# A change to a kernel

A Trainium2 kernel in Tile for eight cores. Each change is traced through the code before it is run; then its result is given, and at the end why.

## The inputs

From the reference program:

~~~python
kernel_name = 'mk_xattn_ffn_d1_seqx_r4_6b7252'
~~~

The reference program's inputs, by name, type and shape, before any split over the cores:

~~~text
x: bfloat16 [2, 512, 1024]
ctx_4096: bfloat16 [2, 1024, 1024]
L0_xattn_x1_scale: bfloat16 [1]
L0_xattn_x1_zp: bfloat16 [1]
L0_xattn_x2_scale: bfloat16 [1]
L0_xattn_x2_zp: bfloat16 [1]
L0_ffn_gate_w: bfloat16 [8, 1024]
L0_ffn_base_w: bfloat16 [1024, 1024]
L0_ffn_base_b: bfloat16 [1024]
L0_ffn_lora_A: bfloat16 [8, 16, 1024]
L0_ffn_lora_B: bfloat16 [8, 1024, 16]
~~~

## The kernel

This version passes the check below.

~~~python
from concourse import bass, mybir
from concourse.libnrt import PhysicalAddress, get_dma_mask_from_physical, logical_to_physical_core_id
from concourse.masks import make_identity
F32 = mybir.dt.float32
BF16 = mybir.dt.bfloat16
F16 = mybir.dt.float16
ALU = mybir.AluOpType
AF = mybir.ActivationFunctionType
ET = mybir.EngineType
P = 128
D = 1024
E = 8
R = 16
EPS = 1e-5
OFF = 1024.0
HALF = 512
Q = 256
AG = R + 1
QR = 32
CQ = (1, 0, 2, 3)
def input_shard_spec():
    return {
        "x": ("core_a", ("core_b", "hbm"), None),
        "ctx_4096": ("core_a", None, None),
        "L0_ffn_lora_B": (None, ("core_a", "core_b", "hbm"), None),
        "L0_ffn_lora_A": (("core_a", "core_b", "hbm"), None, None),
        "L0_ffn_gate_w": (("core_a", "core_b", "hbm"), None),
    }
def _phys(logical, arm):
    return logical_to_physical_core_id(logical % 128, arm.node_id_4, trn_type="TRN2")
def kernel(tc, ins, outs):
    nc = tc.nc
    out = outs[0][:, :, :].flatten_outer_dims()
    x = ins["x"][:, :, :].flatten_outer_dims()
    ctx = ins["ctx_4096"][:, :, :].flatten_outer_dims()
    W = ins["L0_ffn_base_w"][:, :]
    Bv = ins["L0_ffn_base_b"]
    A = ins["L0_ffn_lora_A"][:, :, :]
    LB, G = ins["L0_ffn_lora_B"][:, :, :], ins["L0_ffn_gate_w"][:, :]
    sc = [ins[f"L0_xattn_{n}"] for n in ("x1_scale", "x2_scale", "x2_zp", "x1_zp")]
    v, s, g, pe, sy = nc.vector, nc.scalar, nc.gpsimd, nc.tensor, nc.sync
    with (
        tc.sbuf_pool(name="const", bufs=1) as cp,
        tc.sbuf_pool(name="work", bufs=1) as wp,
        tc.psum_pool(name="pst", bufs=3) as pst,
        tc.psum_pool(name="psm", bufs=1) as psm,
    ):
        def col(nm, n=1, dt=F32):
            return cp.tile([P, n], dt, name=nm)
        eva = wp.tile([P, 8, 9, AG + 1], BF16, name="eva")
        ev = [wp.tile([P, 8, 8, QR], BF16, name=f"ev{q}") for q in range(4)]
        BT = wp.tile([P, 8, 1, P], BF16, name="BT")
        res = [wp.tile([P, 8, Q], BF16, name=f"res{q}") for q in range(4)]
        mine = [wp.tile([P, Q], BF16, name=f"mine{q}") for q in range(4)]
        srow = cp.tile([1, 4], BF16, name="srow")
        idh = cp.tile([P, P], F16, name="idh")
        W2 = 2 * QR
        wa = wp.tile([W2 + AG, D], BF16, name="wa")
        def load_scal(eng, i):
            eng.dma_start(srow[:, i : i + 1], sc[i][:].rearrange("(a b) -> a b", b=1))
        with tc.manual_schedule():
            for i in (0, 3):
                load_scal(g, i)
            g.dma_start(wa[W2 + R :, :], G)
            zt = cp.tile([P, HALF], BF16, name="zt")
            v.memset(zt[:], 0.0)
            bvt = wp.tile([P, D], BF16, name="bvt")
            v.memset(bvt[:], 0.0)
            g.dma_start(bvt[0:1], Bv[:].rearrange("(a b) -> a b", a=1))
            make_identity(nc, idh[:])
        with (
            tc.manual_schedule(),
            tc.collective(
                replica_groups=[list(range(8))],
                shared_outs=[t[:] for t in [eva, BT] + ev + res],
                sems=14,
            ) as cc,
        ):
            nhalf = col("nhalf")
            v.memset(nhalf[:], -0.5)
            R2 = cp.tile([P, P], BF16, name="R2")
            v.memset(R2[:], 0.0)
            ws = wp.tile([P, D], BF16, name="ws")
            v.memset(ws[2 * QR :], 0.0)
            onesm = cp.tile([P, P], BF16, name="onesm")
            v.memset(onesm[:], 1.0)
            sha = wp.tile([P, 9, QR + AG + 1], BF16, name="sha")
            v.memset(sha[:, :, QR + AG :], 0.0)
            xt = wp.tile([P, D], BF16, name="xt")
            cv = ctx.rearrange("(h p j) n -> p h j n", h=2, j=4)
            ct = [wp.tile([P, 2, D], BF16, name=f"ct{c}") for c in range(4)]
            lbt = wp.tile([P, E, R], BF16, name="lbt")
            def load_ctx(lo, hi):
                c, n = lo // 2048, hi - lo
                sy.dma_start(
                    ct[c][:].rearrange("p j n -> p (j n)")[:, lo % 2048 : lo % 2048 + n],
                    cv[:, c // 2].rearrange("p j n -> p (j n)")[:, lo % 4096 : lo % 4096 + n],
                )
            Wv = W.rearrange("(q r i) d -> q r i d", q=4, i=QR)
            def load_w(eng, dst, pair):
                pid = eng.partition_id()
                eng.dma_start(dst, Wv[pair : pair + 2, bass.ds(pid, 1)].rearrange("q r i d -> q (r i) d"))
            for h in range(2):
                sy.dma_start(xt[:, h * HALF : (h + 1) * HALF], x[:, h * HALF : (h + 1) * HALF])
            load_ctx(0, 1408)
            load_scal(sy, 1)
            load_scal(sy, 2)
            load_ctx(1408, 2048)
            load_ctx(2 * D, 3 * D)
            sy.dma_start(wa[W2 : W2 + R, :], A.rearrange("e r d -> (e r) d"))
            for j in range(3, 8):
                load_ctx(j * D, (j + 1) * D)
            warm = col("warm")
            s.activation(warm[:], zt[:, 0:1], AF.Sigmoid)
            onesc = col("onesc", 1, F16)
            v.memset(onesc[:], 1.0)
            onesr = cp.tile([1, P], BF16, name="onesr")
            v.memset(onesr[:], 1.0)
            wmean = cp.tile([P, 8, QR], BF16, name="wmean")
            v.memset(wmean[:], 0.0)
            v.memset(wa[0:1, 0:Q], 0.0)
            load_w(s, wa[0:W2], 0)
            sy.dma_start(lbt[:], LB.rearrange("e p r -> p e r"))
            load_w(sy, ws[0:W2], 2)
            idb = cp.tile([P, P], BF16, name="idb")
            dummy = psm.tile([P, HALF], F32, name="o1")
            def keep_warm(n):
                for _ in range(n):
                    pe.matmul(dummy[:], zt[:, 0:P], zt[:], start=True, stop=True)
            smt = psm.tile([P, HALF], F32, name="sm")
            scal = psm.tile([P, 8], F32, name="o0")
            keep_warm(7)
            pe.matmul(scal[:, 0:3], onesr[:], srow[:, 0:3], start=True, stop=True)
            st1 = cp.tile([P, 2, 6], F32, name="st1")
            for h in range(2):
                v.bn_stats(st1[:, h, :], xt[:, h * HALF : (h + 1) * HALF])
            mv1 = col("mv1", 2)
            v.bn_aggr(mv1[:], st1[:])
            rs = col("rs", 2)
            zo = col("zo", 2)
            sv = col("sv")
            rs1, z1o, rs2, z2o = rs[:, 0:1], zo[:, 0:1], rs[:, 1:2], zo[:, 1:2]
            rstd1 = col("rstd1")
            ve1 = col("ve1")
            nm1 = col("nm1")
            v.tensor_scalar(ve1[:], mv1[:, 1:2], EPS, None, op0=ALU.add)
            g.tensor_tensor(rstd1[:], ve1[:], nhalf[:], op=ALU.pow)
            v.reciprocal(rs[:], scal[:, 0:2])
            v.tensor_scalar(z2o, scal[:, 2:3], OFF, None, op0=ALU.add)
            v.tensor_copy(sv[:], scal[:, 0:1])
            keep_warm(1)
            v.tensor_scalar(nm1[:], mv1[:, 0:1], -1.0, None, op0=ALU.mult)
            rcs, cs0, hif, ff, cs = (col(nm) for nm in ("rcs", "cs0", "hif", "ff", "cs"))
            hib = col("hib", 1, BF16)
            L = cp.tile([P, P], BF16, name="L")
            v.tensor_mul(rcs[:], rs1, rs2)
            v.tensor_mul(cs0[:], sv[:], scal[:, 1:2])
            pe.matmul(smt[:, 0:1], onesr[:], srow[:, 3:4], start=True, stop=True)
            keep_warm(1)
            v.tensor_copy(hib[:], rcs[:])
            nz1 = col("nz1")
            q2 = [wp.tile([P, 2, D], F16, name=f"q2_{c}") for c in range(4)]
            def p1(eng, b, lo=0, hi=D):
                o_, i_ = q2[b // 2][:, b % 2, lo:hi], ct[b // 2][:, b % 2, lo:hi]
                if eng is s:
                    s.activation(o_, i_, AF.Identity, scale=rs2, bias=z2o)
                else:
                    eng.tensor_scalar(o_, i_, rs2, z2o, op0=ALU.mult, op1=ALU.add)
            y = [psm.tile([P, HALF], F32, name=f"y{h}") for h in range(2)]
            q1 = wp.tile([P, D], F16, name="q1")
            q1T = wp.tile([P, 2, 4, P], F16, name="q1T")
            def p2(b, lo=0, hi=D):
                o_ = q2[b // 2][:, b % 2, lo:hi]
                v.tensor_scalar(o_, o_, OFF, OFF + 255.0, op0=ALU.max, op1=ALU.min)
            def mm1(b, hs=(0, 1)):
                for h in hs:
                    pe.matmul(
                        y[h][:],
                        q1T[:, b // 4, b % 4, :],
                        q2[b // 2][:, b % 2, h * HALF : (h + 1) * HALF],
                        start=False,
                        stop=b == 7,
                    )
            a1 = col("a1")
            v.tensor_mul(a1[:], rstd1[:], rs1)
            v.tensor_scalar(z1o, smt[:, 0:1], OFF, None, op0=ALU.add)
            v.tensor_copy(hif[:], hib[:])
            nb1 = col("nb1")
            v.tensor_scalar(nb1[:], nm1[:], a1[:], z1o, op0=ALU.mult, op1=ALU.add)
            v.tensor_copy(idb[:], idh[:])
            p1(s, 0)
            p1(g, 1)
            shw = wp.tile([P, 3, 8, QR], BF16, name="shw")
            tpa = pst.tile([P, 8, W2 + AG + 1], BF16, name="tp")
            for k in range(8):
                pe.transpose(tpa[:, k, 0 : W2 + AG], wa[:, k * P : (k + 1) * P], idb[0 : W2 + AG, 0 : W2 + AG])
            lg = smt[:, P : P + E * R].rearrange("p (e r) -> p e r", r=R)
            rsum = scal[:, 4:5]
            wsum = smt[:, 272 : 272 + QR + AG]
            tpq = [pst.tile([P, 4, P], F16, name="tp") for _ in range(2)]
            def quant(eng, h):
                sl = slice(h * HALF, (h + 1) * HALF)
                eng.tensor_scalar(q1[:, sl], xt[:, sl], a1[:], nb1[:], op0=ALU.mult, op1=ALU.add)
            def clamp(h):
                sl = slice(h * HALF, (h + 1) * HALF)
                v.tensor_scalar(q1[:, sl], q1[:, sl], OFF, OFF + 255.0, op0=ALU.max, op1=ALU.min)
                for j in range(4):
                    pe.transpose(tpq[h][:, j, :], q1[:, bass.ds(h * HALF + j, P, step=4)], idh[:])
            quant(v, 0)
            v.tensor_mul(ff[:], cs0[:], hif[:])
            quant(g, 1)
            clamp(0)
            v.tensor_scalar(L[:], idb[:], hif[:], None, op0=ALU.mult)
            for h in range(2):
                sl = slice(h * HALF, (h + 1) * HALF)
                pe.matmul(y[h][:], L[:], xt[:, sl], start=True, stop=False)
            p1(g, 3)
            p1(s, 2, 0, HALF)
            s.copy(sha[:, 0:8, 0 : QR + AG], tpa[:, :, QR : W2 + AG])
            p1(s, 2, HALF, D)
            p2(0)
            def put_q1T(lo, hi):
                v.tensor_scalar(q1T[:, 0, lo:hi], tpq[0][:, lo:hi], z1o, ff[:], op0=ALU.subtract, op1=ALU.mult)
            v.scalar_tensor_tensor(nz1[:], z1o, -1.0, ff[:], op0=ALU.mult, op1=ALU.mult)
            put_q1T(0, 2)
            for k in range(8):
                pe.matmul(wsum, onesm[:], sha[:, k, 0 : QR + AG], start=k == 0, stop=k == 7)
            mm1(0)
            clamp(1)
            p2(1)
            mm1(1)
            p1(s, 4, 0, HALF + Q)
            put_q1T(2, 4)
            p2(2)
            def add_rsum(lo, hi):
                for k in range(lo, hi):
                    pe.matmul(rsum, q1T[:, k // 4, k % 4, :], onesc[:], start=k == 0, stop=k == 7)
            add_rsum(0, 4)
            mm1(2)
            wdiag = cp.tile([QR, QR], F32, name="wdiag")
            wcol = cp.tile([QR, 1], F32, name="wcol")
            v.scalar_tensor_tensor(
                wdiag[:], wsum[0:QR, 0:QR], 1.0, idb[0:QR, 0:QR], op0=ALU.mult, op1=ALU.mult, accum_out=wcol[:]
            )
            p2(3)
            mm1(3)
            s.activation(q1T[:, 1], tpq[1][:], AF.Identity, scale=ff[:], bias=nz1[:])
            s.copy(sha[:, 8, QR : QR + AG], wsum[:, QR:])
            v.tensor_copy(sha[0:QR, 8, QR + AG :], wcol[:])
            p1(g, 4, HALF + Q, D)
            def send(i, dst, src):
                return cc.remote_dma_broadcast_einops(
                    dst, src, remote_sem=cc.sems[i], repeat="R p k q -> S p R k q", local_sem=cc.sems[3]
                )
            p1(g, 5, HALF, D)
            p1(g, 6, HALF, D)
            inc = send(0, eva[:], sha[:, :, QR:])
            p1(g, 7, HALF + Q, D)
            p2(4)
            mm1(4)
            p1(v, 5, 0, HALF)
            add_rsum(4, 8)
            p1(s, 6, 0, HALF)
            for h in (1, 0):
                p2(5, h * HALF, (h + 1) * HALF)
                mm1(5, (h,))
            v.reciprocal(cs[:], hif[:])
            p1(v, 7, 0, HALF)
            p1(s, 7, HALF, HALF + Q)
            s.copy(shw[:, 0], tpa[:, :, 0:QR])
            ecs = col("ecs")
            s.activation(R2[0:1], onesr[:], AF.Identity, scale=hif[0:1])
            s.activation(ecs[:], hif[:], AF.Square, scale=EPS**0.5)
            for h in range(2):
                p2(6, h * HALF, (h + 1) * HALF)
                mm1(6, (h,))
            sbt = cp.tile([P, 1, P], BF16, name="sbt")
            tpt = pst.tile([P, P], BF16, name="tp")
            tpw = psm.tile([P, 2, 8, QR], BF16, name="o1")
            def turn_w():
                for c in range(2):
                    for k in range(8):
                        rows = slice(c * QR, (c + 1) * QR)
                        pe.transpose(tpw[:, c, k], ws[:, k * P : (k + 1) * P], idb[:, rows])
            mrx = col("mrx")
            v.tensor_mul(mrx[:], mv1[:, 0:1], hif[:])
            nz2o = col("nz2o")
            v.tensor_scalar(nz2o[:], z2o, -1.0, None, op0=ALU.mult)
            for h in range(2):
                p2(7, h * HALF, (h + 1) * HALF)
                mm1(7, (h,))
            ctr = col("ctr")
            v.tensor_scalar(ctr[:], rsum, nz2o[:], mrx[:], op0=ALU.mult, op1=ALU.subtract)
            pe.transpose(tpt[:], lbt[:].rearrange("p e r -> p (e r)"), idb[:])
            turn_w()
            inc += send(0, ev[0][:], sha[:, 0:8, 0:QR])
            cc.wait_inc(cc.sems[0], inc, acquire=[eva[:], ev[0][:]])
            inc = send(1, ev[1][:], shw[:, 0])
            xr = wp.tile([P, D], BF16, name="xr")
            ss = col("ss", 2)
            v.tensor_scalar(xr[:, 0:HALF], y[0][:], ctr[:], None, op0=ALU.add, op1=ALU.add, accum_out=ss[:, 0:1])
            s.activation(xr[:, HALF:], y[1][:], AF.Identity, bias=ctr[:], accum_out=ss[:, 1:2])
            g.tensor_tensor(
                wmean[0:QR],
                idb[0:QR, 0:QR].unsqueeze(1).broadcast_to([QR, 8, QR]),
                eva[0:QR, :, 8, AG:].broadcast_to([QR, 8, QR]),
                op=ALU.mult,
            )
            ncz = col("ncz")
            corr = col("corr")
            v.tensor_mul(ncz[:], nz2o[:], cs[:])
            v.tensor_scalar(sbt[:, 0], tpt[:], 2.0, None, op0=ALU.mult)
            v.tensor_copy(shw[:, 1], tpw[:, 0])
            inc += send(1, BT[:], sbt[:])
            cc.wait_inc(cc.sems[1], inc, acquire=[ev[1][:], BT[:]])
            nmean = col("nmean")
            v.tensor_scalar(nmean[:], ss[:, 0:1], ss[:, 1:2], -1.0 / D, op0=ALU.add, op1=ALU.mult)
            v.tensor_mul(corr[:], rsum, ncz[:])
            junk = wp.tile([P, D], BF16, name="junk")
            vv = col("vv")
            s.activation(junk[:], xr[:], AF.Square, scale=D**-0.5, accum_out=vv[:])
            inc = send(2, ev[2][:], shw[:, 1])
            xrT = wp.tile([P, 8, P], BF16, name="xrT")
            def turn(h):
                tpx = pst.tile([P, 4, P], BF16, name="tp")
                for k in range(4):
                    pe.transpose(tpx[:, k, :], xr[:, (h * 4 + k) * P : (h * 4 + k + 1) * P], idb[:])
                v.tensor_copy(xrT[:, h * 4 : h * 4 + 4], tpx[:])
            turn(0)
            turn(1)
            dmean = cp.tile([P, P], BF16, name="dmean")
            m2 = col("m2")
            g.tensor_mul(m2[:], nmean[:], nmean[:])
            g.tensor_scalar(dmean[:], idb[:], nmean[:], 0.0, op0=ALU.mult, op1=ALU.add)
            v.tensor_copy(shw[:, 2], tpw[:, 1])
            g.tensor_scalar(m2[:], m2[:], -1.0, ecs[:], op0=ALU.mult, op1=ALU.add)
            rstd = col("rstd")
            vs = col("vs")
            g.tensor_add(vs[:], vv[:], m2[:])
            g.tensor_tensor(rstd[:], vs[:], nhalf[:], op=ALU.pow)
            def add_bias(lo, hi):
                h, sl = lo // HALF, slice(lo % HALF, (hi - 1) % HALF + 1)
                pe.matmul(y[h][:, sl], R2[:], bvt[:, lo:hi], start=False, stop=True, skip_group_check=True)
            add_bias(0, HALF)
            add_bias(HALF, HALF + Q)
            x2b = wp.tile([P, D], F32, name="x2b")
            def put_x2b(lo, hi):
                h, sl = lo // HALF, slice(lo % HALF, (hi - 1) % HALF + 1)
                s.activation(x2b[:, lo:hi], y[h][:, sl], AF.Identity, scale=cs[:], bias=corr[:])
            mbs = cp.tile([P, P], BF16, name="mbs")
            mb = psm.tile([P, P], F32, name="o1")
            cc.wait_inc(cc.sems[2], inc, acquire=[ev[2][:]])
            inc = send(7, ev[3][:, :, 0:4], shw[:, 2, 0:4])
            put_x2b(Q, HALF)
            lgg = pst.tile([P, E], F32, name="tp")
            def gates(ks):
                for k in ks:
                    pe.matmul(
                        lgg[:], dmean[:] if k == 8 else xrT[:, k, :], eva[:, :, k, R : R + 1], start=k == 0, stop=k == 7
                    )
            def lows(ks):
                for k in ks:
                    pe.matmul(
                        lg, dmean[:] if k == 8 else xrT[:, k, :], eva[:, :, k, 0:R], start=k == 0, stop=k == 7
                    )
            gates(range(4))
            lows(range(4))
            gates((8, 4, 5, 6, 7))
            lows((8, 4))
            pe.matmul(mb[:], onesm[:], dmean[:], start=True, stop=True)
            lows((5, 6, 7))
            s.copy(mbs[:], mb[:])
            o = [psm.tile([P, Q], F32, name=nm) for nm in ("o0", "o1", "y0", "y1")]
            xnT = wp.tile([P, 8, P], BF16, name="xnT")
            def mm2(q, ks=range(8)):
                for k in ks:
                    pe.matmul(o[q][:], (xnT if q else xrT)[:, k, :], ev[q][:, :, k, :], start=k == 0, stop=False)
                if not q and ks[-1] == 7:
                    pe.matmul(o[q][:], mbs[:], wmean[:], start=False, stop=False)
            top = col("top", 8)
            v.max(top[:], lgg[:])
            gl = col("gl", E)
            v.tensor_scalar(gl[:], lgg[:], 2.0, None, op0=ALU.mult)
            wm = col("wm", E)
            v.tensor_tensor(wm[:], lgg[:], top[:, 1:2].broadcast_to([P, E]), op=ALU.is_ge)
            z = col("z", E)
            v.scalar_tensor_tensor(
                z[:], gl[:], top[:, 0:1], top[:, 1:2].broadcast_to([P, E]), op0=ALU.subtract, op1=ALU.subtract
            )
            lowm = cp.tile([P, E, R], BF16, name="lowm")
            v.tensor_mul(lowm[:], lg, wm[:].unsqueeze(2).broadcast_to([P, E, R]))
            mm2(0, range(5))
            def centre(eng, lo, hi):
                eng.tensor_tensor(
                    xnT[:, lo:hi], xrT[:, lo:hi], mbs[:].unsqueeze(1).broadcast_to([P, hi - lo, P]), op=ALU.add
                )
            centre(g, 4, 8)
            centre(v, 0, 3)
            tpl = pst.tile([P, P], BF16, name="tp")
            pe.transpose(tpl[:], lowm[:].rearrange("p e r -> p (e r)"), idb[:])
            sg = cp.tile([P, E, R], F16, name="sg")
            s.activation(sg[:], z[:].unsqueeze(2).broadcast_to([P, E, R]), AF.Sigmoid, scale=rstd[:])
            lowT = cp.tile([P, P], BF16, name="lowT")
            v.tensor_copy(lowT[:], tpl[:])
            mm2(0, (5,))
            put_x2b(0, Q)
            sgT = pst.tile([P, P], F16, name="tp")
            pe.transpose(sgT[:], sg[:].rearrange("p e r -> p (e r)"), idh[:])
            mm2(0, (6, 7))
            wlT = cp.tile([P, P], BF16, name="wlT")
            v.tensor_mul(wlT[:], lowT[:], sgT[:])
            centre(v, 3, 4)
            def finish(q):
                cl = slice(CQ[q] * Q, (CQ[q] + 1) * Q)
                pe.matmul(o[q][:].rearrange("p (r d) -> p r d", r=2), wlT[:], BT[:, 2 * CQ[q] : 2 * CQ[q] + 2, 0, :], start=False, stop=True)
                v.scalar_tensor_tensor(mine[q][:], o[q][:], rstd[:], x2b[:, cl], op0=ALU.mult, op1=ALU.add)
            def sem(q, r):
                if r >= 4:
                    return cc.sems[(4, 5, 6, 0)[q]]
                if q < 2 and r == 1:
                    return cc.sems[12 + q]
                return cc.sems[8 + q]
            def target(arm):
                me = arm.logical % 8
                dst = _phys(arm.logical - me, arm)
                return me, PhysicalAddress.from_phys(dst), get_dma_mask_from_physical(arm.pa.phys, dst)
            def result(arm, q):
                me, pa, mask = target(arm)
                cc.remote_dma(
                    res[q][:, me, :],
                    mine[q][:],
                    remote_sem=sem(q, me),
                    pid=pa.pnc,
                    routing_id=pa.rid,
                    dma_engine_mask=mask,
                    local_sem=cc.sems[3],
                )
            mm2(1, (0,))
            finish(0)
            for arm in tc.SwitchCoreId([ET.Pool]):
                if arm.logical % 8:
                    result(arm, 0)
            inc += send(7, ev[3][:, :, 4:8], shw[:, 2, 4:8])
            cc.wait_inc(cc.sems[7], inc, acquire=[ev[3][:]])
            mm2(1, (1, 2, 4, 5, 6, 7, 3))
            finish(1)
            add_bias(HALF + Q, D)
            put_x2b(HALF, D)
            for q in (2, 3):
                mm2(q)
                finish(q)
            outv = out.rearrange("(r p) f -> p r f", p=P)
            sources = [sha[:], shw[:], sbt[:]] + [m[:] for m in mine]
            for arm in tc.SwitchCoreId([ET.Pool, ET.SP, ET.Activation]):
                me = arm.logical % 8
                base = arm.logical - me
                if me:
                    for q in (1, 2, 3):
                        result(arm, q)
                    cc.wait_inc(
                        cc.sems[3],
                        7 * g.remote_dma_broadcast_local_sem_inc + 4 * target(arm)[2].bit_count(),
                        acquire_for_writing=sources,
                        block_collective=True,
                    )
                else:
                    bits = [0] + [
                        get_dma_mask_from_physical(_phys(base + r, arm), arm.pa.phys).bit_count()
                        for r in range(1, 8)
                    ]
                    def store(eng, q, lo, hi):
                        src = res[q][:, lo:hi] if lo else mine[q][:].unsqueeze(1)
                        if lo:
                            cc.wait_inc(sem(q, lo), sum(bits[lo:hi]), acquire=[src])
                        eng.dma_start(outv[:, lo:hi, CQ[q] * Q : (CQ[q] + 1) * Q], src)
                    for eng, q, lo, hi in (
                        (g, 0, 0, 1),
                        (g, 0, 1, 2),
                        (g, 1, 0, 1),
                        (sy, 0, 2, 4),
                        (g, 1, 1, 2),
                        (sy, 0, 4, 8),
                        (s, 1, 2, 4),
                        (sy, 1, 4, 8),
                        (g, 2, 0, 1),
                        (g, 3, 0, 1),
                        (sy, 2, 1, 4),
                        (sy, 2, 4, 8),
                        (sy, 3, 1, 4),
                        (sy, 3, 4, 8),
                    ):
                        store(eng, q, lo, hi)
                    cc.wait_inc(
                        cc.sems[3],
                        7 * g.remote_dma_broadcast_local_sem_inc,
                        acquire_for_writing=sources[:3],
                        block_collective=True,
                    )
~~~

## The check

Each version is built for the chip and then run in the instruction-level simulator with its race detector on. The run must end, and the outputs must be finite and agree with the reference within bounds. A version can fail by a data race, a semaphore race, a deadlock, NaN or inf, wrong values, a read of memory that it has not written, or a refusal by the build. The simulator fills memory that was never written with NaN and refuses most reads of bytes that still belong to an earlier tile. Tile gives a tile its slot at its first write; tiles of one tag take their slots in the order in which the code first writes them, while other ready work may be reordered; a deadlock over slots is found when the kernel is built.

## Change 1, to the kernel above

~~~diff
--- before.py
+++ after.py
@@ -142,14 +142,14 @@
             rs1, z1o, rs2, z2o = rs[:, 0:1], zo[:, 0:1], rs[:, 1:2], zo[:, 1:2]
             rstd1 = col("rstd1")
             ve1 = col("ve1")
-            nm1 = col("nm1")
             v.tensor_scalar(ve1[:], mv1[:, 1:2], EPS, None, op0=ALU.add)
             g.tensor_tensor(rstd1[:], ve1[:], nhalf[:], op=ALU.pow)
             v.reciprocal(rs[:], scal[:, 0:2])
             v.tensor_scalar(z2o, scal[:, 2:3], OFF, None, op0=ALU.add)
             v.tensor_copy(sv[:], scal[:, 0:1])
             keep_warm(1)
-            v.tensor_scalar(nm1[:], mv1[:, 0:1], -1.0, None, op0=ALU.mult)
+            nrs = col("nrs")
+            v.scalar_tensor_tensor(nrs[:], mv1[:, 0:1], -1.0, rs1, op0=ALU.mult, op1=ALU.mult)
             rcs, cs0, hif, ff, cs = (col(nm) for nm in ("rcs", "cs0", "hif", "ff", "cs"))
             hib = col("hib", 1, BF16)
             L = cp.tile([P, P], BF16, name="L")
@@ -184,10 +184,8 @@
             a1 = col("a1")
             v.tensor_mul(a1[:], rstd1[:], rs1)
             v.tensor_scalar(z1o, smt[:, 0:1], OFF, None, op0=ALU.add)
-            v.tensor_copy(hif[:], hib[:])
             nb1 = col("nb1")
-            v.tensor_scalar(nb1[:], nm1[:], a1[:], z1o, op0=ALU.mult, op1=ALU.add)
-            v.tensor_copy(idb[:], idh[:])
+            v.scalar_tensor_tensor(nb1[:], nrs[:], rstd1[:], z1o, op0=ALU.mult, op1=ALU.add)
             p1(s, 0)
             p1(g, 1)
             shw = wp.tile([P, 3, 8, QR], BF16, name="shw")
@@ -207,6 +205,8 @@
                 for j in range(4):
                     pe.transpose(tpq[h][:, j, :], q1[:, bass.ds(h * HALF + j, P, step=4)], idh[:])
             quant(v, 0)
+            v.tensor_copy(hif[:], hib[:])
+            v.tensor_copy(idb[:], idh[:])
             v.tensor_mul(ff[:], cs0[:], hif[:])
             quant(g, 1)
             clamp(0)
~~~

### Trace

1. The diff by hunk.
 - Hunk 1 drops the column `nm1` and its negation of `mv1[:, 0:1]`. It adds `nrs` ([P, 1] F32, pool `const`), written by `v.scalar_tensor_tensor(nrs[:], mv1[:, 0:1], -1.0, rs1, ...)`.
 - Hunk 2 removes `v.tensor_copy(hif[:], hib[:])` and `v.tensor_copy(idb[:], idh[:])` from around `nb1`, and forms `nb1` from `nrs`, `rstd1` and `z1o`.
 - Hunk 3 puts the two copies back after `quant(v, 0)`.
 - No PSUM bank, semaphore or pool tag is added.

2. Hunk 1: is every operand of `nrs` written first? `mv1` comes from `v.bn_aggr(mv1[:], st1[:])`. `rs1` is `rs[:, 0:1]`, written by `v.reciprocal(rs[:], scal[:, 0:2])`, which stands three Vector instructions earlier. Both are F32 in SBUF and start at partition 0, so the two-input instruction mixes no quadrants. The only reader of `nm1` was the old `nb1` line, which is also replaced, so no name dangles. `nrs` takes the 4 bytes per partition that `nm1` gave up. This closes.

3. Hunk 2, the arithmetic. Old: `nm1 * a1 + z1o` with `a1 = rstd1 * rs1`, so -mean·rstd1·rs1 + z1o. New: `nrs * rstd1 + z1o` with nrs = -mean·rs1, so -mean·rs1·rstd1 + z1o. The value is equal up to fp32 rounding. `rstd1` is written by `g.tensor_tensor(rstd1[:], ve1[:], nhalf[:], op=ALU.pow)`; the dependency through SBUF is tracked, and `a1` already reads it on Vector. `z1o` is written one line before. `a1` is still formed for `quant`. No fault here.

4. Hunk 3, `hif`. Its new place is after `quant(v, 0)` and directly before `v.tensor_mul(ff[:], cs0[:], hif[:])`. The readers are `ff`, then `L` (`v.tensor_scalar(L[:], idb[:], hif[:], ...)`), then `cs`, `R2`, `ecs` and `mrx`. All stand below the new line. Does anything between the old place and the new one read it? `p1(s, 0)` and `p1(g, 1)` read `rs2` and `z2o`; `quant(v, 0)` reads `a1` and `nb1`. None reads `hif`, so this part closes.

5. Hunk 3, `idb`. The lines between the old place and the new one, in order: `p1(s, 0)`, `p1(g, 1)`, `shw = ...`, `tpa = pst.tile([P, 8, W2 + AG + 1], BF16, name="tp")`, then
 `for k in range(8): pe.transpose(tpa[:, k, 0 : W2 + AG], wa[:, k * P : (k + 1) * P], idb[0 : W2 + AG, 0 : W2 + AG])`.
 Here W2 + AG = 64 + 17 = 81. Trip k = 0 reads `idb[0:81, 0:81]`, k = 4 reads the same square, and k = 7 reads it again. The next lines are views, the two `tpq` tiles and the definitions of `quant` and `clamp`, then `quant(v, 0)`, and only then `v.tensor_copy(idb[:], idh[:])`. All eight transposes are therefore issued in the code before the copy.

6. Is there another writer of `idb` above the loop? `idb = cp.tile([P, P], BF16, name="idb")` only declares it. `make_identity(nc, idh[:])` fills `idh`, a different F16 tile. The `keep_warm` matmuls read `zt`. No DMA, memset or shared collective buffer names `idb`. So its first write is the moved copy, and the eight transposes read it earlier.

7. Can dependency tracking turn the order round? Tile builds read-after-write edges from the access history as the code is traced. At the transposes the history of `idb` holds no write, so there is no edge from the copy to them; the later copy instead becomes a write after those reads and has to wait for them. Waiting on Vector cannot supply the data. The enclosing `tc.manual_schedule()` gives no reason for the copy to overtake them either.

8. What the read meets: a tile gets its slot at its first write, and `idb` has none at trip k = 0, so the access is to a tile that holds nothing. If the address is settled anyway, the bytes are unwritten and filled with NaN. The read itself precedes any NaN in a result.

9. Remaining places: later uses of `idb` (`L`, `wdiag`, `tpt`, `turn_w`, `turn`, `dmean`, `lowm`) stand below the copy and see a proper identity. `clamp` uses `idh`, written earlier. The semaphores and remote sends are untouched.

10. Weighing: the rewrite of `nb1` and the move of `hif` are sound. The move of `idb` below the `tpa` transposes is a certain fault on every schedule, since its only writer follows its first eight readers. The forecast is a read of memory not yet written, met at the first `tpa` transpose.

Verdict before the run: it reads memory that it has not written, or goes out of bounds (chance of passing: 2 in 100).

### Result

The version read memory that it had not written, or went out of bounds.

~~~text
concourse.bass_interp.WorkerFailure: Worker process crashed during simulation: 1 (exit code 1), 2 (exit code 1), 3 (exit code 1), 4 (exit code 1), 5 (exit code 1), 6 (exit code 1), 7 (exit code 1), 8 (exit code 1)
Worker 1 raised RuntimeError: Attempt to read data for sbuf tensor idb_188 (id: 40) accessed memory that's uninitialized
(The other workers' errors are in this exception's `raised`, and on stderr.)
~~~

## Trying a fix

Steps 5 and 6 found this fault: the message's uninitialized sbuf tensor `idb_188` is the tile `idb`, read by the eight `tpa` transposes before the moved copy, its only writer. A repair has to write `idb` above that loop; `hif` may stay where the change put it, after `quant(v, 0)`.

~~~diff
--- before.py
+++ after.py
@@ -187,4 +187,5 @@
             nb1 = col("nb1")
             v.scalar_tensor_tensor(nb1[:], nrs[:], rstd1[:], z1o, op0=ALU.mult, op1=ALU.add)
+            v.tensor_copy(idb[:], idh[:])
             p1(s, 0)
             p1(g, 1)
@@ -207,5 +208,4 @@
             quant(v, 0)
             v.tensor_copy(hif[:], hib[:])
-            v.tensor_copy(idb[:], idh[:])
             v.tensor_mul(ff[:], cs0[:], hif[:])
             quant(g, 1)
~~~

The copy into `idb` again precedes its first reader, so every transpose finds a written identity, and `L` and the later readers stay below it. `hif` is still written before `ff`, its first reader. What remains new is the rounding of `nb1`, which can move a value of `q1` near a rounding tie by one step; that risk to the bounds is small. No tile, bank or semaphore count changes. Chance of passing: 93 in 100.

The patched version passed the check.

The pass confirms that writing `idb` above the `tpa` loop cures the fault; the patched version was not run on a chip. The patch gives up the later place of the `idb` copy, a part of the change, and keeps `nrs`, the new `nb1` and the moved `hif` copy, which passed only together. The copy could also stand directly above the loop, after `p1(g, 1)`.

## Why change 1 failed

The rule comes from the check and the code: a read may rely only on a write traced before it, and the simulator refuses bytes never written in a transpose's identity. Before the change the `idb` copy stood after `nb1` and above the loop, so the transposes waited for it.

A chip would be harmed too (not run). The Trainium skill gives a TensorE transpose as the input transposed times the identity, so leftover SBUF bytes in `idb`, unless they happened to be an identity, would corrupt `tpa`, and through it `sha` and `shw[:, 0]`, weights sent to every core.

The trace in hindsight. The forecast was right. Steps 5 and 6 decided it.
- Step 1: "No PSUM bank, semaphore or pool tag is added" is likely false as to the tag, since tiles share slots by `name=`: `nrs` comes in and `nm1` goes.
- Step 3: "`z1o` is written one line before" is false; `nb1 = col("nb1")` stands between, so two lines, though it is the preceding Vector instruction.
- Step 4: "directly before" is false; the `idb` copy lies between the `hif` copy and `ff`.
- Step 9's list of later uses omits the `wmean[0:QR]` product, which also reads `idb`.

Step 7's edges rest partly on assumed builder behaviour; step 8's slot rule is stated in the check. The failing run does not show the edges themselves, only that the build succeeded and the simulator met the unwritten bytes. The patched version's pass agrees with step 10 that the rewrite of `nb1` and the move of `hif` are sound.

To carry over. When a change moves the first write of a tile down past other code, list every reader between the old and the new place, including loops on other engines, and check that none reads the tile before its first write.
